# Transpose of the last normalised token chunk moved from the tensor engine to block DMAs and vector transposes in the lead-in

A Trainium2 kernel in Tile, reviewed for correctness before it was run.

## The reference

~~~python
import numpy as np
import jax
import jax.numpy as jnp
def _softmax(x, axis=-1):
    return jax.nn.softmax(x, axis=axis)
def _gelu(x):
    return jax.nn.gelu(x, approximate=True)
def _silu(x):
    return jax.nn.silu(x)
def _sigmoid(x):
    return jax.nn.sigmoid(x)
def _layernorm(x, axis=-1, eps=1e-05):
    m = jnp.mean(x, axis=axis, keepdims=True)
    v = jnp.var(x, axis=axis, keepdims=True)
    return (x - m) / jnp.sqrt(v + eps)
def _scatter_add(tgt, idx, src, axis=0):
    return tgt.at[idx].add(src)
def _segment_sum(src, seg, n):
    return jax.ops.segment_sum(src, seg, n)
kernel_name = 'mk_prb_d1_jaxref_r8_60bc6a'
def setup_inputs(seed: int=0):
    np.random.seed(seed)
    _w = jnp.asarray
    def _L0_attn_setup():
        import jax, jax.numpy as jnp
        import numpy as np
        H = 16
        D = 128
        key = jax.random.key(seed)
        k1, k2, k3 = jax.random.split(key, 3)
        B, S, dim = (2, 256, 256)
        x = jax.random.normal(k1, (B, S, dim), dtype=jnp.float32)
        Wqkv = jax.random.normal(k2, ((H + 2 * H) * D, dim), dtype=jnp.float32) * 0.02
        Wout = jax.random.normal(k3, (dim, H * D), dtype=jnp.float32) * 0.02
        return {'x': x, 'Wqkv': Wqkv, 'Wout': Wout}
    _L0_attn_in = _L0_attn_setup()
    def _L0_ffn_setup():
        import jax, jax.numpy as jnp
        import numpy as np
        EPS = 1e-08
        def _quantize(w):
            gamma = jnp.mean(jnp.abs(w))
            return jnp.clip(jnp.round(w / (gamma + EPS)), -1.0, 1.0)
        def _bitlinear(x, w):
            return jnp.matmul(x, _quantize(w).T)
        key = jax.random.key(seed)
        k1, k2, k3, k4 = jax.random.split(key, 4)
        d, h = (256, 704)
        x = jax.random.normal(k1, (4, 256, d), dtype=jnp.float32)
        w1 = jax.random.normal(k2, (h, d), dtype=jnp.float32)
        w2 = jax.random.normal(k3, (h, d), dtype=jnp.float32)
        w3 = jax.random.normal(k4, (d, h), dtype=jnp.float32)
        return {'x': x, 'w1': w1, 'w2': w2, 'w3': w3}
    _L0_ffn_in = _L0_ffn_setup()
    _d = {'L0_attn_x': _L0_attn_in['x'], 'L0_attn_Wqkv': _L0_attn_in['Wqkv'], 'L0_attn_Wout': _L0_attn_in['Wout'], 'L0_ffn_w1': _L0_ffn_in['w1'], 'L0_ffn_w2': _L0_ffn_in['w2'], 'L0_ffn_w3': _L0_ffn_in['w3']}
    _x0 = _d['L0_attn_x']
    _d['L0_attn_x'] = jax.random.normal(jax.random.fold_in(jax.random.key(seed), 1), (1, 2048, 256), dtype=_x0.dtype)
    del _x0
    return _d
def reference(L0_attn_x, L0_attn_Wqkv, L0_attn_Wout, L0_ffn_w1, L0_ffn_w2, L0_ffn_w3):
    def _L0_attn_ref(x, Wqkv, Wout):
        import jax, jax.numpy as jnp
        import numpy as np
        H = 16
        D = 128
        B, S, _ = x.shape
        qkv = jnp.einsum('bsd,ed->bse', x, Wqkv)
        qkv = qkv.reshape(B, S, 3 * H, D)
        q = qkv[:, :, :H]
        k = qkv[:, :, H:2 * H]
        v = qkv[:, :, 2 * H:]
        logits = jnp.einsum('bqhd,bkhd->bhqk', q, k) * D ** (-0.5)
        w = jax.nn.softmax(logits.astype(jnp.float32), axis=-1).astype(logits.dtype)
        out = jnp.einsum('bhqk,bkhd->bqhd', w, v).reshape(B, S, H * D)
        return jnp.einsum('bse,de->bsd', out, Wout)
    def _L0_ffn_ref(x, w1, w2, w3):
        import jax, jax.numpy as jnp
        import numpy as np
        EPS = 1e-08
        def _quantize(w):
            gamma = jnp.mean(jnp.abs(w))
            return jnp.clip(jnp.round(w / (gamma + EPS)), -1.0, 1.0)
        def _bitlinear(x, w):
            return jnp.matmul(x, _quantize(w).T)
        x1 = _bitlinear(x, w1)
        x2 = _bitlinear(x, w2)
        hidden = jax.nn.sigmoid(x1) * x2
        return _bitlinear(hidden, w3)
    x = L0_attn_x
    xn = _layernorm(x, axis=-1)
    x = x + _L0_attn_ref(xn, L0_attn_Wqkv, L0_attn_Wout) + _L0_ffn_ref(xn, L0_ffn_w1, L0_ffn_w2, L0_ffn_w3)
    return x
_drawn_inputs = setup_inputs
def setup_inputs(seed=0):
    import zlib
    import numpy as np
    out = dict(_drawn_inputs(seed))
    spreads = {}
    factors = {'L0_attn_Wqkv': 8.0, 'L0_attn_Wout': 8.0}
    for name, (base, spread) in spreads.items():
        noise = np.random.default_rng([zlib.crc32(name.encode()), seed]).standard_normal(out[name].shape)
        drawn = base * np.exp(spread * noise) if base else spread * noise
        out[name] = jnp.asarray(drawn.astype(out[name].dtype))
    for name, factor in factors.items():
        out[name] = (out[name] * factor).astype(out[name].dtype)
    return out
~~~

## The kernel before

This version passed the check below.

~~~python
from contextlib import ExitStack
import concourse.bass as bass
import concourse.tile as tile
from concourse import mybir
from concourse.masks import make_identity
from concourse._compat import with_exitstack
F32 = mybir.dt.float32
F32R = mybir.dt.float32r
AF = mybir.ActivationFunctionType
ALU = mybir.AluOpType
AX = mybir.AxisListType
LN_EPS = 1e-05
Q_EPS = 1e-08
@with_exitstack
def layernorm_attention_bitffn_kernel(
    ctx: ExitStack,
    tc: tile.TileContext,
    x: bass.AP,
    wqkvT: bass.AP,
    woutT: bass.AP,
    w1T: bass.AP,
    w2T: bass.AP,
    w3T: bass.AP,
    out: bass.AP,
):
    nc = tc.nc
    P = 128
    S, DM = x.shape
    FF = w1T.shape[1]
    D = P
    HD = woutT.shape[0]
    H = HD // D
    KC = DM // P
    QB = 512
    NB = S // QB
    TB = QB // P
    NKT = S // P
    KQ = NKT // TB
    HALF = S // 2
    FC = -(-FF // P)
    G = 2
    SCALE = D ** -0.5
    LEAD = TB + 2
    const = ctx.enter_context(tc.tile_pool(name="const", bufs=1))
    wpool = ctx.enter_context(tc.tile_pool(name="wpool", bufs=1))
    kvpool = ctx.enter_context(tc.tile_pool(name="kvpool", bufs=2))
    small = ctx.enter_context(tc.tile_pool(name="small", bufs=4))
    ps_s = ctx.enter_context(tc.tile_pool(name="ps_s", bufs=3, space=bass.MemoryType.PSUM))
    ps_av = ctx.enter_context(tc.tile_pool(name="ps_av", bufs=1, space=bass.MemoryType.PSUM))
    ps_m = ctx.enter_context(tc.tile_pool(name="ps_m", bufs=1, space=bass.MemoryType.PSUM))
    ident = const.tile([P, P], F32, tag="ident", name="ident")
    make_identity(nc, ident)
    xnT = const.tile([P, KC, S], F32, tag="xnT", name="xnT")
    weights = {}
    lead_in = True
    def load_weights(g: int, what: str, queue=nc.sync):
        if what == "o":
            w = wpool.tile([P, G, DM], F32, tag="wvo", name=f"wo{g}")
            src = woutT[g * G * D : (g + 1) * G * D, :].rearrange("(h p) e -> p h e", p=P)
        else:
            tag = "wvo" if what == "v" else f"w{what}"
            w = wpool.tile([P, KC, G * D], F32, tag=tag, name=f"w{what}{g}")
            lo = "qkv".index(what) * HD + g * G * D
            src = wqkvT[:, lo : lo + G * D].rearrange("(c p) e -> p c e", p=P)
        queue.dma_start(w, src)
        weights[g, what] = w
    banks = []
    def bank(shape, name: str):
        pool, tag = ((ps_m, "m"), (ps_av, "av"))[len(banks) % 2] if lead_in else (ps_m, "m")
        banks.append(name)
        return pool.tile(shape, F32, tag=tag, name=name)
    kTs, qTs, vs = {}, {}, {}
    xnT_k = xnT.rearrange("p d (k j r) -> p d j k r", j=P // 32, r=32)
    def k_piece(h: int, c: int):
        if c == 0:
            kTs[h] = kvpool.tile([P, S], F32, tag="kT", name=f"kT{h}")
        w = weights[h // G, "k"]
        pm = bank([P, QB], f"pk{h}_{c}")
        for d in range(KC):
            nc.tensor.matmul(
                pm, w[:, d, bass.ts(h % G, D)], xnT_k[:, d, c],
                start=(d == 0), stop=(d == KC - 1),
            )
        nc.scalar.copy(kTs[h][:, bass.ts(c, QB)], pm)
    def q_piece(h: int, c: int):
        w = weights[h // G, "q"]
        pm = bank([P, QB], f"pq{h}_{c}")
        for d in range(KC):
            nc.tensor.matmul(
                pm, w[:, d, bass.ts(h % G, D)], xnT[:, d, bass.ts(c, QB)],
                start=(d == 0), stop=(d == KC - 1),
            )
        qT = kvpool.tile([P, QB], F32, tag="qT", name=f"qT{h}_{c}", bufs=NB + 2)
        nc.scalar.activation(qT, pm, AF.Copy, scale=SCALE)
        qTs[h, c] = qT
    ws, ts = {}, {}
    def weight_sums(h: int):
        wk, wq = (weights[h // G, i][:, :, bass.ts(h % G, D)] for i in "kq")
        w = wpool.tile([P, 4, D], F32, tag="ws", name=f"ws{h}")
        add, sub = ALU.add, ALU.subtract
        nc.gpsimd.tensor_tensor(w[:, 0], wq[:, 0], wq[:, 1], add)
        nc.gpsimd.tensor_tensor(w[:, 1], w[:, 0], wk[:, 0], sub)
        nc.gpsimd.tensor_tensor(w[:, 2], wk[:, 0], wq[:, 0], sub)
        nc.gpsimd.tensor_tensor(w[:, 3], wk[:, 1], w[:, 1], sub)
        ws[h] = w
    def x_sums(c: int):
        t = apool.tile([P, 4, QB], F32, tag=f"t{c}", name=f"t{c}", bufs=1)
        x00, x10 = (xnT[:, d, bass.ts(c, QB)] for d in range(KC))
        x01, x11 = (xnT[:, d, bass.ts(c + 1, QB)] for d in range(KC))
        for i, (a, b) in enumerate(((x01, x00), (x11, t[:, 0]), (x11, x01), (x10, t[:, 1]))):
            nc.gpsimd.tensor_tensor(t[:, i], a, b, ALU.subtract)
        ts[c] = t
    def fast_product(h: int, b: int, i: int, second: bool):
        c = b // 2 * 2
        wk, wq = (weights[h // G, i][:, :, bass.ts(h % G, D)] for i in "kq")
        w, t = ws[h], ts[c]
        x00, x10 = (xnT[:, d, bass.ts(c, QB)] for d in range(KC))
        x11 = xnT[:, 1, bass.ts(c + 1, QB)]
        lhs, rhs = {
            (0, 0): ((wk[:, 0], x00), (w[:, 1], t[:, 1])),
            (0, 1): ((w[:, 2], t[:, 2]), (wq[:, 1], t[:, 3])),
            (1, 0): ((w[:, 0], t[:, 0]), (w[:, 3], x11)),
            (1, 1): ((wk[:, 1], x10),),
        }[b % 2, i][second]
        pm = ps_m.tile([P, QB], F32, tag="m", name=f"pw{h}_{b}_{i}_{int(second)}")
        nc.tensor.matmul(pm, lhs, rhs, start=True, stop=True)
        return pm
    def fast_read(h: int, b: int, i: int, second: bool, pm):
        c = b // 2 * 2
        if (b % 2, i) == (0, 0):
            if not second:
                if c == 0:
                    kTs[h] = kvpool.tile([P, S], F32, tag="kT", name=f"kT{h}")
                for j in range(2):
                    qTs[h, c + j] = kvpool.tile(
                        [P, QB], F32, tag="qT", name=f"qT{h}_{c + j}", bufs=NB + 2
                    )
        k0, k1 = (
            kTs[h].rearrange("p (j k r) -> p k j r", j=P // 32, r=32)[:, j * TB : (j + 1) * TB]
            for j in (c, c + 1)
        )
        q0, q1 = qTs[h, c], qTs[h, c + 1]
        pk = pm.rearrange("p (k j r) -> p k j r", j=P // 32, r=32)
        def q_sum(q, base):
            nc.vector.scalar_tensor_tensor(q, pm, SCALE, base, ALU.mult, ALU.add)
        def k_sum(k, base):
            nc.vector.tensor_tensor(k, pk, base, ALU.add)
        if (b % 2, i) == (0, 0):
            if not second:
                nc.vector.tensor_copy(k0, pk)
            else:
                k_sum(k1, k0)
        elif (b % 2, i) == (0, 1):
            if not second:
                q_sum(q1, q0)
            else:
                q_sum(q0, q1)
        elif (b % 2, i) == (1, 0):
            if not second:
                q_sum(q1, q1)
            k_sum(k1, k1)
        else:
            k_sum(k0, k0)
    def fast_scaled(h: int, b: int):
        c = b // 2 * 2
        k1 = kTs[h].rearrange("p (j k r) -> p k j r", j=P // 32, r=32)[:, (c + 1) * TB : (c + 2) * TB]
        q0 = qTs[h, c].rearrange("p (k j r) -> p k j r", j=P // 32, r=32)
        nc.vector.tensor_scalar(q0, k1, SCALE, None, ALU.mult)
    NV = NKT // 2
    osums = const.tile([P, 2, DM // P, QB], F32, tag="osums", name="osums")
    o3 = const.tile([P, 3, QB], F32, tag="o3", name="o3")
    rinvs = [
        [const.tile([P, 32], F32, tag=f"r{i}{j}", name=f"r{i}{j}") for j in range(2)]
        for i in range(2)
    ]
    def v_piece(g: int, i: int):
        w = weights[g, "v"]
        pm = bank([P, 2, G * D], f"pv{g}_{i}")
        for j in range(2):
            for d in range(KC):
                nc.tensor.matmul(
                    pm[:, j, :], xnT[:, d, bass.ts(2 * i + j, P)], w[:, d, :],
                    start=(d == 0), stop=(d == KC - 1),
                )
        for j in range(G):
            k = v_place(g * G + j, 2 * i)
            nc.scalar.copy(v_tile(g * G + j)[:, k : k + 2], pm[:, :, bass.ts(j, D)])
    def v_tile(h: int):
        if h == 1:
            return osums.rearrange("p b e (k d) -> p (b e k) d", d=D)
        if h not in vs:
            vs[h] = kvpool.tile([P, NKT, D], F32, tag="v", name=f"v{h}", bufs=3)
        return vs[h]
    def v_place(h: int, k: int):
        return (k + NKT // 2) % NKT if h == 1 else k
    def v_sums(g: int):
        wv = weights[g, "v"]
        sums_of(wv[:, :, D:], wv[:, :, :D], f"wvs{g}")
    def sums_of(k, q, name: str):
        w = wpool.tile([P, 4, D], F32, tag="wx", name=name)
        nc.gpsimd.tensor_tensor(w[:, 0], q[:, 0], q[:, 1], ALU.add)
        nc.gpsimd.tensor_tensor(w[:, 1], w[:, 0], k[:, 0], ALU.subtract)
        nc.gpsimd.tensor_tensor(w[:, 2], k[:, 0], q[:, 0], ALU.subtract)
        nc.gpsimd.tensor_tensor(w[:, 3], k[:, 1], w[:, 1], ALU.subtract)
        wxs[name] = w
    def fast_v_product(g: int, m: int, second: bool):
        half, m = divmod(m, NB)
        wv, w, t = weights[g, "v"], wxs[f"wvs{g}"], ts[2 * half]
        x00, x10 = (xnT[:, d, bass.ts(2 * half, QB)] for d in range(KC))
        x11 = xnT[:, 1, bass.ts(2 * half + 1, QB)]
        lhs, rhs = (
            ((wv[:, 0, D:], x00), (w[:, 1], t[:, 1])),
            ((w[:, 2], t[:, 2]), (wv[:, 1, :D], t[:, 3])),
            ((w[:, 0], t[:, 0]), (w[:, 3], x11)),
            ((wv[:, 1, D:], x10),),
        )[m][second]
        pm = ps_m.tile([P, QB], F32, tag="m", name=f"pvw{g}_{half}_{m}_{int(second)}")
        nc.tensor.matmul(pm, lhs, rhs, start=True, stop=True)
        return pm
    def v_half(h: int, half: int):
        return v_tile(h)[:, half * NKT // 2 : (half + 1) * NKT // 2]
    def fast_v_read(g: int, m: int, second: bool, pm):
        half, m = divmod(m, NB)
        q, k = (
            v_half(g * G + i, half).rearrange("p k d -> p (k d)").rearrange(
                "p (j k r) -> p k j r", j=P // 32, r=32
            )
            for i in range(G)
        )
        k0, k1, q0, q1 = k[:, :TB], k[:, TB:], q[:, :TB], q[:, TB:]
        pm = pm.rearrange("p (k j r) -> p k j r", j=P // 32, r=32)
        if (m, second) == (0, False):
            nc.vector.tensor_copy(k0, pm)
            return
        todo = {
            (0, True): ((k1, k0),), (1, False): ((q1, k1),), (1, True): ((q0, q1),),
            (2, False): ((q1, q1), (k1, k1)), (2, True): ((k1, k1),), (3, False): ((k0, k0),),
        }[m, second]
        for o, i in todo:
            nc.vector.tensor_tensor(o, pm, i, ALU.add)
    def v_exchanged(h: int, half: int):
        v = v_half(h, half).rearrange("p k d -> p (k d)")
        for j in range(P // 32):
            for q in range(P // 32):
                nc.gpsimd.dma_start(
                    v_part[q // 2][bass.ts(j, 32), bass.ts(q % 2, S // 8)],
                    v[bass.ts(q, 32), bass.ts(j, S // 8)],
                )
    def v_transposed(h: int, half: int):
        v = v_half(h, half).rearrange("p k (q r) -> p q k r", r=32)
        for u in range(2):
            nc.vector.transpose(
                v[:, 2 * u : 2 * u + 2], v_part[u].rearrange("p (q k r) -> p q k r", q=2, r=32)
            )
    wxs, v_part = {}, [xnT[:, 0, bass.ts(c, QB)] for c in (1, 3)]
    ppool = ctx.enter_context(tc.tile_pool(name="ppool", bufs=2))
    front = ExitStack()
    fw = front.enter_context(tc.tile_pool(name="ffw", bufs=1))
    ys = [fw.tile([P, TB, DM], F32, tag=f"y{c}", name=f"y{c}") for c in range(NB)]
    away = ctx.enter_context(tc.tile_pool(name="away", bufs=1, space=bass.MemoryType.DRAM))
    yds = [away.tile([P, DM // P, QB], F32, tag=f"yd{c}", name=f"yd{c}") for c in range(NB)]
    ods = [
        [away.tile([P, QB], F32, tag=f"od{h}_{c}", name=f"od{h}_{c}") for c in range(NB)]
        for h in range(2 * G)
    ]
    rds = [away.tile([TB, P], F32, tag=f"rd{i}", name=f"rd{i}") for i in range(2)]
    def loads(fraw):
        def load_x(c: int, lo: int, hi: int, queue):
            queue.dma_start(
                ys[c][:, lo:hi],
                x[c * QB + lo * P : c * QB + hi * P, :].rearrange("(t p) d -> p t d", p=P),
            )
        load_x(0, 0, 1, nc.sync)
        load_x(0, 1, 2, nc.scalar)
        load_weights(0, "v")
        load_x(0, 2, TB, nc.scalar)
        load_x(1, 0, 2, nc.sync)
        load_x(1, 2, TB, nc.scalar)
        load_weights(0, "q")
        load_x(2, 0, TB, nc.sync)
        load_x(3, 0, TB, nc.sync)
        raw = []
        for i, src in enumerate((w1T, w2T)):
            w = fraw.tile([P, KC, FF], F32, tag=f"w{i}", name=f"w{i}s")
            nc.sync.dma_start(w, src.rearrange("(c p) f -> p c f", p=P))
            raw.append(w)
        w = fraw.tile([P, FC, DM], F32, tag="w2", name="w2s")
        whole = FF // P
        rest = FF - whole * P
        if rest:
            nc.gpsimd.memset(w[:LAST, whole, :], 0.0)
        nc.sync.dma_start(
            w[:, :whole, :], w3T[: whole * P, :].rearrange("(c p) e -> p c e", p=P)
        )
        if rest:
            nc.sync.dma_start(w[LAST:, whole, :], w3T[whole * P :, :])
        raw.append(w)
        load_weights(0, "k")
        return raw
    xns = {}
    def normalized(fraw, c: int, t0: int = 0, t1: int = TB):
        y = ys[c]
        m = t1 - t0
        mv = fraw.tile([P, m, 2], F32, tag=f"mv{m}", name=f"mv{c}_{t0}", bufs=2)
        for t in range(t0, t1):
            st = fraw.tile([P, 6], F32, tag="st", name=f"st{c}_{t}", bufs=4)
            nc.vector.bn_stats(st, y[:, t, :])
            nc.vector.bn_aggr(mv[:, t - t0, :], st)
        ve = fraw.tile([P, m], F32, tag=f"ve{m}", name=f"ve{c}_{t0}", bufs=2)
        nc.vector.tensor_scalar(ve, mv[:, :, 1], LN_EPS, None, ALU.add)
        sd = fraw.tile([P, m], F32, tag=f"sd{m}", name=f"sd{c}_{t0}", bufs=2)
        nc.scalar.activation(sd, ve, AF.Sqrt)
        r0 = fraw.tile([P, m], F32, tag=f"r0{m}", name=f"r0{c}_{t0}", bufs=2)
        nc.vector.reciprocal(r0, sd)
        e0 = fraw.tile([P, m], F32, tag=f"e0{m}", name=f"e0{c}_{t0}", bufs=2)
        nc.vector.scalar_tensor_tensor(e0, ve, -0.5, r0, ALU.mult, ALU.mult)
        nc.vector.tensor_tensor(e0, e0, r0, ALU.mult)
        rstd = fraw.tile([P, m], F32, tag=f"rstd{m}", name=f"rstd{c}_{t0}", bufs=2)
        nc.vector.scalar_tensor_tensor(rstd, e0, 1.5, r0, ALU.add, ALU.mult)
        if t0 == 0:
            xns[c] = fraw.tile([P, TB, DM], F32, tag="xn", name=f"xn{c}")
        for t in range(t0, t1):
            nc.vector.tensor_scalar(
                xns[c][:, t, :], y[:, t, :], mv[:, t - t0, 0:1], rstd[:, t - t0 : t - t0 + 1],
                ALU.subtract, ALU.mult,
            )
    def turned(c: int, t0: int = 0, t1: int = TB):
        pt = ps_s.tile([P, KC, QB], F32, tag="s", name=f"pxn{c}_{t0}")
        for d in range(KC):
            for t in range(t0, t1):
                nc.tensor.transpose(
                    pt[:, d, bass.ts(t - t0, P)], xns[c][:, t, bass.ts(d, P)], ident
                )
        m = (t1 - t0) * P
        nc.scalar.copy(xnT[:, :, c * QB + t0 * P : c * QB + t0 * P + m], pt[:, :, :m])
    LAST = P - FF % P
    ones = fw.tile([P, P], F32, tag="ones", name="ones")
    quantized, pgs, asums = {}, [], []
    def magnitude(fraw, i: int, w):
        wf = w.rearrange("p c f -> p (c f)")
        scratch = fraw.tile([P, FC * DM], mybir.dt.bfloat16, tag="abs", name=f"abs{i}")
        asum = fraw.tile([P, 1], F32, tag=f"asum{i}", name=f"asum{i}")
        nc.scalar.activation(scratch[:, : wf.shape[1]], wf, AF.Abs, accum_out=asum)
        asums.append(asum)
    def magnitude_of_all(i: int):
        if i == 0:
            pgs.append(ps_s.tile([P, 2, QB], F32, tag="s", name="pg"))
        nc.tensor.matmul(pgs[0][:, 0, i : i + 1], ones, asums[i], start=True, stop=True)
    def quantize(fraw, i: int, w):
        wf = w.rearrange("p c f -> p (c f)")
        pos = fraw.tile([P, 1], F32, tag=f"pos{i}", name=f"pos{i}")
        neg = fraw.tile([P, 1], F32, tag=f"neg{i}", name=f"neg{i}")
        nc.vector.tensor_scalar(
            pos, pgs[0][:, 0, i : i + 1], 0.5 / (FF * DM), 0.5 * Q_EPS, ALU.mult, ALU.add
        )
        nc.vector.tensor_scalar(neg, pos, -1.0, None, ALU.mult)
        low = fraw.tile([P, FC * DM], F32, tag="low", name=f"low{i}")
        lo = low[:, : wf.shape[1]]
        nc.vector.tensor_scalar(lo, wf, neg, None, ALU.is_lt)
        lo = lo.rearrange("p (c f) -> p c f", c=w.shape[1])
        if i == 0:
            quantized["last"] = fw.tile([P, KC, P], F32R, tag="wlast", name="wlast")
        whole = FF // P * P if i < 2 else w.shape[2]
        wq = fw.tile([P, w.shape[1], whole], F32R, tag=f"w{i}q", name=f"w{i}q")
        parts = [(wq, 0, whole)]
        if i < 2:
            parts.append((quantized["last"][:, :, i * LAST : (i + 1) * LAST], whole, FF))
        for o, f0, f1 in parts:
            nc.vector.scalar_tensor_tensor(
                o, w[:, :, f0:f1], pos, lo[:, :, f0:f1], ALU.is_gt, ALU.subtract
            )
        quantized[i] = wq
    xs, hids, yTs = {}, {}, {}
    assert 2 * (FF % P) == P
    def halved(high, low, full):
        nc.scalar.copy(high, full)
        nc.vector.tensor_tensor(low, full, high, ALU.subtract)
    def halved_x(c: int):
        xs[c] = [
            fw.tile([P, KC, QB], F32R, tag=f"x{i}", name=f"x{i}{c}", bufs=2) for i in "hl"
        ]
        halved(xs[c][0], xs[c][1], xnT[:, :, bass.ts(c, QB)])
    def hidden(fp, c: int, f: int):
        ph = ps_s.tile([P, 2, QB], F32, tag="s", name=f"ph{c}_{f}")
        todo = [(d, i) for i in (1, 0) for d in range(KC)]
        if f == FC - 1:
            ws = [quantized["last"]]
        else:
            ws = [quantized[j][:, :, bass.ts(f, P)] for j in range(2)]
        for j, w in enumerate(ws):
            for d, i in todo:
                nc.tensor.matmul(
                    ph[:, j, :], w[:, d], xs[c][i][:, d],
                    start=((d, i) == todo[0]), stop=((d, i) == todo[-1]),
                )
        p0 = LAST if f == FC - 1 else 0
        sg = fp.tile([P, QB], F32, tag="sg", name=f"sg{c}_{f}", bufs=2)
        nc.scalar.activation(sg[p0:], ph[: P - p0, 0, :], AF.Sigmoid)
        nc.vector.tensor_tensor(sg[p0:], sg[p0:], ph[p0:, len(ws) - 1, :], ALU.mult)
        hid = [fp.tile([P, QB], F32R, tag=f"hid{i}", name=f"hid{i}{c}_{f}", bufs=4) for i in "hl"]
        halved(hid[0][p0:], hid[1][p0:], sg[p0:])
        hids[c, f] = hid
    def summed(fp, c: int, f: int):
        p0 = LAST if f == FC - 1 else 0
        if f == 0:
            yTs[c] = [
                (ps_m, ps_av)[e].tile([P, QB], F32, tag=("m", "av")[e], name=f"pf{c}_{e}")
                for e in range(DM // P)
            ]
        hid = hids.pop((c, f))
        for e in range(DM // P):
            for i in (1, 0):
                nc.tensor.matmul(
                    yTs[c][e], quantized[2][p0:, f, bass.ts(e, P)], hid[i][p0:],
                    start=(f == 0 and i == 1), stop=(f == FC - 1 and i == 0),
                )
        if f == FC - 1:
            yT = fp.tile([P, DM // P, QB], F32, tag="yT", name=f"yT{c}", bufs=1)
            for e in range(DM // P):
                nc.scalar.copy(
                    yT[:, e].rearrange("p (j t r) -> p t j r", t=TB, r=32),
                    yTs[c][e].rearrange("p (t j r) -> p t j r", t=TB, r=32),
                )
            nc.sync.dma_start(yds[c], yT)
    with tc.manual_schedule():
        nc.gpsimd.memset(ones, 1.0)
        for i in range(2):
            nc.gpsimd.memset(rinvs[i][0], 0.0)
        idle = ps_s.tile([P, 2, QB], F32, tag="s", name="idle")
        for i in range(20):
            nc.tensor.transpose(idle[:, i % 2, :P], ident, ident)
        with tc.tile_pool(name="fraw", bufs=1) as fraw:
            raw = loads(fraw)
            normalized(fraw, 0, 0, 2)
            turned(0, 0, 2)
            normalized(fraw, 0, 2, TB)
            v_piece(0, 0)
            turned(0, 2, TB)
            normalized(fraw, 1)
            q_piece(0, 0)
            v_piece(0, 1)
            turned(1, 0, 2)
            turned(1, 2, TB)
            normalized(fraw, 2)
            magnitude(fraw, 0, raw[0])
            v_piece(0, 2)
            q_piece(0, 1)
            magnitude_of_all(0)
            v_piece(0, 3)
            turned(2, 0, 2)
            turned(2, 2, TB)
            normalized(fraw, 3)
            quantize(fraw, 0, raw[0])
            magnitude(fraw, 1, raw[1])
            v_piece(0, 4)
            q_piece(0, 2)
            magnitude_of_all(1)
            turned(3)
            quantize(fraw, 1, raw[1])
            magnitude(fraw, 2, raw[2])
            v_piece(0, 5)
            k_piece(0, 0)
            magnitude_of_all(2)
            halved_x(0)
            quantize(fraw, len(raw) - 1, raw[-1])
        k_piece(0, 1)
        fp = front.enter_context(tc.tile_pool(name="ffn", bufs=2))
        chunks = [(c, f) for c in range(NB) for f in range(FC)]
        for i, (c, f) in enumerate(chunks):
            hidden(fp, c, f)
            if f == 2 and c + 1 < NB:
                halved_x(c + 1)
            if i < 2:
                k_piece(0, i + 2)
            else:
                summed(fp, *chunks[i - 2])
        warm = small.tile([P, 1], F32, tag="warm", name="warm", bufs=1)
        nc.scalar.activation(warm, ident[:, 0:1], AF.Exp)
    NQ = P // 32
    SP_DMAS = 10
    blocks = [(h, b) for h in range(H) for b in range(NB)]
    sums, exps, parts, pTs, avs, rbs = {}, {}, {}, {}, {}, {}
    def scores(v: int, late=None):
        n, t = divmod(v, TB)
        h, b = blocks[n]
        halves, ps = [], []
        mx = small.tile([P, 2], F32, tag="mx", name=f"mx{v}")
        for i in range(2):
            s = ps_s.tile([P, HALF], F32, tag="s", name=f"s{v}_{i}")
            for j in range(HALF // QB):
                nc.tensor.matmul(
                    s[:, bass.ts(j, QB)], qTs[h, b][:, bass.ts(t, P)],
                    kTs[h][:, i * HALF + j * QB : i * HALF + (j + 1) * QB],
                    start=True, stop=True,
                )
            nc.vector.tensor_reduce(mx[:, i : i + 1], s, AX.X, ALU.max)
            halves.append(s)
        nm = small.tile([P, 1], F32, tag="nm", name=f"nm{v}")
        nc.vector.tensor_reduce(nm, mx, AX.X, ALU.max, negate=True)
        if t == 0:
            sums[n] = small.tile([P, TB, 2], F32, tag="sum", name=f"sum{n}")
        if late:
            late()
        for i, s in enumerate(halves):
            p = ppool.tile([P, HALF], F32, tag="p", name=f"p{v}_{i}", bufs=4)
            nc.scalar.activation(
                p, s, AF.Exp, bias=nm, accum_out=sums[n][:, t, i : i + 1],
            )
            ps.append(p)
        exps[v] = ps
    def exchanged(v: int):
        ps = exps.pop(v)
        parts[v] = [
            ppool.tile([P, 2, S // NQ], F32, tag=f"part{i}", name=f"part{v}_{i}") for i in range(2)
        ]
        todo = [(j + 2 * a, g + 2 * i) for a in range(2) for i in range(2) for j in range(2) for g in range(2)]
        for m, (j, g) in enumerate(todo):
            queue = nc.sync if m < SP_DMAS else nc.scalar
            if v > len(blocks) * TB - 3:
                queue = (nc.sync, nc.scalar)[m % 2]
            queue.dma_start(
                parts[v][g // 2][bass.ts(j, 32), g % 2, :],
                ps[j // 2][bass.ts(g, 32), bass.ts(j % 2, S // NQ)],
            )
    def inverses(n: int):
        if n >= NBK - NB:
            r = small.tile([P, TB], F32, tag="rlast", name=f"rlast{n}")
            nc.vector.tensor_tensor(r, sums[n][:, :, 0], sums[n][:, :, 1], ALU.add)
            nc.vector.reciprocal(r, r)
            rbs[n] = r
            return
        ri, riT = rinvs[n % 2]
        nc.vector.tensor_tensor(ri[:, :TB], sums[n][:, :, 0], sums[n][:, :, 1], ALU.add)
        nc.vector.reciprocal(ri[:, :TB], ri[:, :TB])
        nc.vector.transpose(riT, ri)
        for j in range(P // 32):
            nc.gpsimd.dma_start(
                rds[n % 2][:, bass.ts(j, 32)], riT[32 * j : 32 * j + TB, :]
            )
    def spread(n: int):
        if n < NBK - NB:
            nc.gpsimd.dma_start(oT, rds[n % 2].rearrange("t p -> (t p)").partition_broadcast(P))
            rbs[n] = oT
    def transposed(v: int):
        n, t = divmod(v, TB)
        if t == 0:
            pTs[n] = apool.tile([P, TB, NQ, S // NQ], F32, tag="pT", name=f"pT{n}")
        for i, part in enumerate(parts.pop(v)):
            nc.vector.transpose(pTs[n][:, t, 2 * i : 2 * i + 2], part)
    def weighted(n: int, k: int, part=None):
        h, b = blocks[n]
        t0, t1 = (0, TB) if part is None else (part * TB // 2, (part + 1) * TB // 2)
        if k == 0:
            pool, tag = (ps_s, "s") if part == 0 else (ps_av, "av")
            avs[n] = pool.tile([P, QB], F32, tag=tag, name=f"av{n}_{t0}")
        av = avs[n][:, : (t1 - t0) * P]
        nc.tensor.matmul(
            av, v_tile(h)[:, v_place(h, k), :],
            pTs[n][:, t0:t1].rearrange("p t g (k q) -> p (t g) k q", q=32)[:, :, k, :],
            start=(k == 0), stop=(k == NKT - 1),
        )
        if k == NKT - 1:
            m = 1 if part == 1 else t1 - t0
            for t in range(t0, t1, m):
                o, a = oT[:, t * P : (t + m) * P], av[:, (t - t0) * P : (t - t0 + m) * P]
                if n < NBK - NB:
                    nc.vector.tensor_tensor(o, a, rbs[n][:, t * P : (t + m) * P], ALU.mult)
                else:
                    nc.vector.tensor_copy(o, a)
    def put_away(n: int):
        h, b = blocks[n]
        nc.gpsimd.dma_start(ods[h % (2 * G)][b], oT)
    def o_fetched(g: int, pair: int, i: int, head: int, c: int):
        nc.gpsimd.dma_start(o3[:, i], ods[(g * G + head) % (2 * G)][2 * pair + c])
    def y_moved(pair: int, c: int, back: bool):
        y, yd = osums[:, c], yds[2 * pair + c]
        nc.gpsimd.dma_start(*((yd, y) if back else (y, yd)))
    def o_difference(i: int, a: int, b: int):
        nc.gpsimd.tensor_tensor(o3[:, i], o3[:, a], o3[:, b], ALU.subtract)
    def o_moved(g: int, i: int, t: int):
        pair, more = i // 2, i == 1
        at = i % 2, t
        if at == (0, 0):
            o_difference(1, 2, 1)
            y_moved(pair, 0, False)
        elif at == (0, 1):
            o_difference(0, 1, 0)
        elif at == (0, 2):
            o_fetched(g, pair, 2, 1, 0)
        elif at == (1, 0):
            o_difference(2, 2, 1)
            if more:
                o_fetched(g, 1, 0, 0, 0)
        elif at == (1, 1):
            y_moved(pair, 1, True)
        elif at == (1, 2):
            if more:
                y_moved(1, 1, False)
                o_fetched(g, 1, 1, 0, 1)
            else:
                y_moved(pair, 0, True)
        elif at == (1, 3) and more:
            y_moved(pair, 0, True)
            o_fetched(g, 1, 2, 1, 1)
            o_difference(1, 1, 0)
    def o_begun(g: int, i: int, t: int):
        at = i, t
        if at == (6, 2):
            o_fetched(g, 0, 0, 0, 0)
        elif at == (6, 3):
            o_fetched(g, 0, 1, 0, 1)
        elif at == (7, 1):
            o_difference(1, 1, 0)
        elif at == (7, 2):
            o_fetched(g, 0, 2, 1, 1)
        if at == ((6, 3) if g else (7, 2)):
            y_moved(0, 1, False)
    def o_parts(g: int, m: int):
        w = weights[g, "o"]
        k, q = w[:, :, :P], w[:, :, P:]
        s = wxs[f"wos{g}"]
        k0, k1, q0, q1 = (0, 0), (1, 0), (0, 1), (1, 1)
        return (
            ((s[:, 0], 1, (k1, q1)), (s[:, 3], 2, (k1,))),
            ((k[:, 0], 0, (k1, q1, k0, q0)),),
            ((s[:, 2], 0, (q0, q1)), (k[:, 1], 2, (k0,))),
            ((s[:, 1], 1, (k1, q0, q1)), (q[:, 1], 2, (q0,))),
        )[m % NB]
    def fast_o_product(g: int, m: int, second: bool):
        lhs, i, _ = o_parts(g, m)[second]
        pm = ps_m.tile([P, QB], F32, tag="m", name=f"pow{g}_{m}_{int(second)}")
        nc.tensor.matmul(pm, lhs, o3[:, i], start=True, stop=True)
        return pm
    def fast_o_read(g: int, m: int, second: bool, pm):
        pm = pm.rearrange("p (t j r) -> p t j r", t=TB, r=32)
        for c, e in o_parts(g, m)[second][2]:
            y = osums[:, c, e].rearrange("p (j t r) -> p t j r", t=TB, r=32)
            nc.vector.tensor_tensor(y, pm, y, ALU.add)
    sofar = {}
    def turning_back(b: int):
        for i in range(P // 32):
            part = v_part[i // 2][:, bass.ts(i % 2, DM)].rearrange("p (e q) -> p e q", q=P)
            for j in range(P // 32):
                nc.gpsimd.dma_start(
                    part[bass.ts(j, 32)], yds[b][bass.ts(i, 32), :, bass.ts(j, P)]
                )
    def turned_back(b: int):
        if b % 2 == 0:
            tag, bufs = (("v", 3), ("kT", 2))[b // 2]
            y = kvpool.tile([P, S], F32, tag=tag, name=f"ya{b}", bufs=bufs)
            y = y.rearrange("p (b t d) -> p b t d", b=2, d=DM)
            sofar[b], sofar[b + 1] = y[:, 0], y[:, 1]
        yv = sofar[b].rearrange("p t (e i s) -> p i e t s", e=DM // P, s=32)
        for i in range(P // 32):
            part = v_part[i // 2][:, bass.ts(i % 2, DM)]
            nc.vector.transpose(
                yv[:, i], part.rearrange("p (e t r) -> p e t r", t=TB, r=32)
            )
        for u in range(2):
            nc.gpsimd.dma_start(
                v_part[u].rearrange("p (t d) -> p t d", d=DM),
                x[b * QB + 2 * u * P : b * QB + 2 * (u + 1) * P, :].rearrange(
                    "(t p) d -> p t d", p=P
                ),
            )
    def x_added(b: int):
        for u in range(2):
            y = sofar[b][:, 2 * u : 2 * u + 2]
            nc.gpsimd.tensor_tensor(
                y, v_part[u].rearrange("p (t d) -> p t d", d=DM), y, ALU.add
            )
    def opened(b: int, u: int, pool=ps_m, tag: str = "m"):
        pm = pool.tile([P, 2, DM], F32, tag=tag, name=f"pp{b}_{u}")
        for j in range(2):
            nc.tensor.matmul(
                pm[:, j], o3[:, b % 2, bass.ts(2 * u + j, P)], weights[H // G - 1, "o"][:, 0, :],
                start=True, stop=True,
            )
        y = sofar[b][:, 2 * u : 2 * u + 2]
        nc.vector.tensor_tensor(y, pm, y, ALU.add)
    def projected(n: int, u: int, pool=ps_m, tag: str = "m"):
        b = blocks[n][1]
        y = sofar[b]
        m = 1 if n == NBK - 1 and u else 2
        pms = []
        for j in range(2):
            t = 2 * u + j
            if j % m == 0:
                pm = pool.tile([P, m, DM], F32, tag=tag, name=f"po{n}_{u}_{j}")
            pms.append(pm[:, j % m, :])
            nc.tensor.matmul(
                pms[j], oT[:, bass.ts(t, P)], weights[H // G - 1, "o"][:, 1, :],
                start=True, stop=True,
            )
        for j in range(2):
            t = 2 * u + j
            nc.vector.scalar_tensor_tensor(
                y[:, t, :], pms[j], rbs[n][:, t : t + 1], y[:, t, :], ALU.mult, ALU.add
            )
            if j or n == NBK - 1:
                t0 = t if n == NBK - 1 else t - 1
                queue = nc.scalar if n == NBK - 1 and j else nc.sync
                (queue if n > NBK - 3 else nc.gpsimd).dma_start(
                    out[b * QB + t0 * P : b * QB + (t + 1) * P, :].rearrange(
                        "(t p) d -> p t d", p=P
                    ),
                    y[:, t0 : t + 1, :],
                )
    NBK = len(blocks)
    GB = G * NB
    first = {
        1: [("v", 0, NV - 1), ("k", 1, 0)], 2: [("k", 1, 1), ("q", 0, NB - 1)],
        3: [("k", 1, 2), ("q", 1, 0)], 4: [("k", 1, 3), ("q", 1, 1)],
        5: [("q", 1, 2), ("v", 0, NV - 2)],
    }
    made = {p for todo in first.values() for p in todo}
    def between(n: int, t: int):
        g, i = divmod(n, GB)
        last = NBK - NB
        how = {
            (5, 0): (v_exchanged, 0, 0), (5, 2): (v_transposed, 0, 0), (6, 1): (v_transposed, 1, 0),
            (7, 0): (v_exchanged, 0, 1), (7, 2): (v_transposed, 0, 1),
        }.get((i, t))
        if t == 0:
            if 0 < n <= last:
                put_away(n - 1)
        if t == 1:
            spread(n)
            if i == NB - 1 and g + 1 < H // G:
                load_weights(g + 1, "v", nc.gpsimd)
            elif i == GB - 1 and n < last or n == last - 1:
                load_weights(g, "o", nc.gpsimd)
        if g and i < NB:
            o_moved(g - 1, i, t)
        elif n < last:
            o_begun(g, i, t)
        if how and g + 1 < H // G:
            how[0]((g + 1) * G + how[1], how[2])
        if n >= last - 1 and t == (1 if n < last else 2):
            b = n + 1 - last
            nc.gpsimd.dma_start(o3[:, b % 2], ods[(H - 2) % (2 * G)][b])
        if g and (i, t) == (0, 1):
            v_transposed(g * G + 1, 1)
        if t == 2:
            if i == GB - 1 and n < last:
                wo = weights[g, "o"]
                sums_of(wo[:, :, :P], wo[:, :, P:], f"wos{g}")
            if i in (5, 7) and g + 1 < H // G:
                v_exchanged((g + 1) * G + 1, i // 2 - 2)
        if t == 3:
            if i == NB - 1 and g + 1 < H // G:
                v_sums(g + 1)
        b, r = divmod(n * TB + t - ((last - 2) * TB + 1), TB)
        if r == 0 and 0 < b <= NB:
            x_added(b - 1)
        if r == 0 and 0 <= b < NB:
            turning_back(b)
        if r == 2 and 0 <= b < NB:
            turned_back(b)
    with tc.manual_schedule():
        for u in range(-LEAD, (NBK - 1) * TB):
            n, t = divmod(u, TB)
            v = u + LEAD
            lead_in = u < 0
            more = v < NBK * TB
            h, b = blocks[v // TB] if more else (H, 0)
            seven = 2 <= h + 1 < H and v % TB < 2
            hi = h + 1, b, v % TB
            product, read, twice = fast_product, fast_read, (b % 2, v % TB) != (1, 1)
            g, i = divmod(n, GB)
            if n >= NB and t < 2:
                i, j = divmod(i, NB)
                j = 2 * j + t
                if not i:
                    seven, hi = True, (g - 1, j)
                    product, read, twice = fast_o_product, fast_o_read, j % NB != 1
                elif g + 1 < H // G:
                    seven, hi = True, (g + 1, j)
                    product, read, twice = fast_v_product, fast_v_read, j % NB != NB - 1
            pms = []
            def beside():
                if v == 0:
                    for c, f in chunks[-2:]:
                        summed(fp, c, f)
                if seven:
                    pms.append(product(*hi, False))
                    read(*hi, False, pms[0])
            if more:
                scores(v, late=beside)
            if lead_in:
                for what, hg, i in first.get(v, ()):
                    {"q": q_piece, "k": k_piece, "v": v_piece}[what](hg, i)
                if v == 1:
                    front.close()
                    apool = ctx.enter_context(tc.tile_pool(name="apool", bufs=2))
                    oT = apool.tile([P, QB], F32, tag="oT", name="oT", bufs=1)
                    for c in range(0, NB, 2):
                        x_sums(c)
            elif t == 1 and n > NBK - NB:
                projected(n - 1, 0)
            if n >= NBK - NB and t in (0, 3):
                opened(n - NBK + NB, t // 3, *((ps_m, "m") if more else (ps_s, "s")))
            if h == 0:
                if v % TB == 0 and ("k", 1, b) not in made:
                    k_piece(1, b)
                elif v % TB == 1 and ("q", 1, b) not in made:
                    q_piece(1, b)
            if b == NB - 1 and h + 2 < H:
                if h % G == 0 and v % TB in (0, 2):
                    load_weights(h // G + 1, "qk"[v % TB // 2], nc.gpsimd)
                if v % TB == 3:
                    weight_sums(h + 2)
            first_of_pair = product is fast_product and (b % 2, v % TB) == (0, 0)
            twice = seven and twice
            ahead = KQ // 2 if first_of_pair else KQ - 1
            if u >= 0:
                for k in range(t * KQ, t * KQ + ahead):
                    weighted(n, k)
            if twice:
                pms.append(product(*hi, True))
            if t == 2 and -1 <= n < NBK - 1:
                inverses(n + 1)
            if v > 1 and v - 2 < NBK * TB - 2:
                transposed(v - 2)
            if twice:
                read(*hi, True, pms[1])
            if seven and first_of_pair:
                fast_scaled(h + 1, b)
            if more and t != TB - 1:
                exchanged(v)
            if u >= 0:
                for k in range(t * KQ + ahead, (t + 1) * KQ):
                    weighted(n, k)
            if more and t == TB - 1:
                exchanged(v)
            if v == NBK * TB + 1:
                transposed(v - 3)
                transposed(v - 2)
            if t == 2 and n > NBK - NB:
                projected(n - 1, 1)
            if u >= 0:
                between(n, t)
        n = NBK - 1
        for k in range(NKT):
            weighted(n, k, 0)
            if k in (KQ - 1, 3 * KQ - 1):
                projected(n - 1, k // (2 * KQ), ps_s, "s")
            elif k == 2 * KQ - 1:
                opened(NB - 1, 0, ps_s, "s")
        for k in range(NKT):
            weighted(n, k, 1)
            if k == KQ - 1:
                opened(NB - 1, 1, ps_s, "s")
                projected(n, 0, ps_m, "m")
        projected(n, 1, ps_s, "s")
def kernel(**inputs):
    import numpy as _np
    import concourse.bacc as _bacc
    import concourse.tile as _tile
    from concourse import mybir as _mybir
    from concourse.bass_utils import run_bass_kernel_spmd as _run
    x = _np.asarray(inputs["L0_attn_x"])
    laid = {
        "x": x.reshape(x.shape[1:]),
        "wqkvT": _np.asarray(inputs["L0_attn_Wqkv"]).T,
        "woutT": _np.asarray(inputs["L0_attn_Wout"]).T,
        "w1T": _np.asarray(inputs["L0_ffn_w1"]).T,
        "w2T": _np.asarray(inputs["L0_ffn_w2"]).T,
        "w3T": _np.asarray(inputs["L0_ffn_w3"]).T,
    }
    nc = _bacc.Bacc("TRN2", target_bir_lowering=False, num_devices=1)
    arrays, args = {}, []
    for name, a in laid.items():
        a = _np.ascontiguousarray(a)
        arrays[f"in_{name}_dram"] = a
        args.append(
            nc.dram_tensor(
                f"in_{name}_dram", a.shape, _mybir.dt.from_np(a.dtype), kind="ExternalInput"
            ).ap()
        )
    args.append(
        nc.dram_tensor(
            "out_0_dram", laid["x"].shape, _mybir.dt.from_np(x.dtype), kind="ExternalOutput"
        ).ap()
    )
    with _tile.TileContext(nc) as tc:
        layernorm_attention_bitffn_kernel(tc, *args)
    r = _run(nc, [arrays], core_ids=[0])
    return r.results[0]["out_0_dram"].reshape(x.shape)
~~~

## The change

The lead-in transposes the last 512 normalised tokens into `xnT` without tensor-engine transposes, a PSUM slot or a scalar-engine evacuation. `normalized` writes that chunk in a quarter-major layout, so sixteen DMAs on two queues can exchange 32-partition blocks with contiguous 1 KiB rows. Four vector-engine 32x32 block transposes then finish the turn straight into `xnT`. The exchange buffers borrow the `part0` and `part1` slots of `ppool`, which are idle until attention starts.

~~~diff
--- before.py
+++ after.py
@@ -319,11 +319,39 @@
         nc.vector.scalar_tensor_tensor(rstd, e0, 1.5, r0, ALU.add, ALU.mult)
         if t0 == 0:
             xns[c] = fraw.tile([P, TB, DM], F32, tag="xn", name=f"xn{c}")
         for t in range(t0, t1):
+            xn, yt = xns[c][:, t, :], y[:, t, :]
+            if c == NB - 1:
+                xn = quarters(xns[c])[:, :, t]
+                yt = yt.rearrange("p (e j s) -> p j e s", j=P // 32, s=32)
             nc.vector.tensor_scalar(
-                xns[c][:, t, :], y[:, t, :], mv[:, t - t0, 0:1], rstd[:, t - t0 : t - t0 + 1],
+                xn, yt, mv[:, t - t0, 0:1], rstd[:, t - t0 : t - t0 + 1],
                 ALU.subtract, ALU.mult,
+            )
+    def quarters(xn):
+        return xn.rearrange("p t d -> p (t d)").rearrange(
+            "p (j t e s) -> p j t e s", j=P // 32, t=TB, s=32
+        )
+    lasts = []
+    def last_moved():
+        src = quarters(xns[NB - 1])
+        for i in range(2):
+            lasts.append(ppool.tile([P, 2, S // 4], F32, tag=f"part{i}", name=f"xpart{i}"))
+        for i in range(P // 32):
+            for j in range(P // 32):
+                (nc.sync, nc.gpsimd)[j % 2].dma_start(
+                    lasts[i // 2][bass.ts(j, 32), i % 2, : TB * KC * 32],
+                    src[bass.ts(i, 32), j].rearrange("p t e s -> p (t e s)"),
+                )
+    def last_turned():
+        xv = xnT[:, :, (NB - 1) * QB :].rearrange("p e (t i r) -> p i t e r", t=TB, r=32)
+        for i in range(P // 32):
+            nc.vector.transpose(
+                xv[:, i],
+                lasts[i // 2][:, i % 2, : TB * KC * 32].rearrange(
+                    "p (t e s) -> p t e s", t=TB, s=32
+                ),
             )
     def turned(c: int, t0: int = 0, t1: int = TB):
         pt = ps_s.tile([P, KC, QB], F32, tag="s", name=f"pxn{c}_{t0}")
         for d in range(KC):
@@ -449,21 +477,22 @@
             v_piece(0, 3)
             turned(2, 0, 2)
             turned(2, 2, TB)
             normalized(fraw, 3)
+            last_moved()
             quantize(fraw, 0, raw[0])
             magnitude(fraw, 1, raw[1])
             v_piece(0, 4)
             q_piece(0, 2)
             magnitude_of_all(1)
-            turned(3)
             quantize(fraw, 1, raw[1])
             magnitude(fraw, 2, raw[2])
             v_piece(0, 5)
             k_piece(0, 0)
             magnitude_of_all(2)
             halved_x(0)
             quantize(fraw, len(raw) - 1, raw[-1])
+            last_turned()
         k_piece(0, 1)
         fp = front.enter_context(tc.tile_pool(name="ffn", bufs=2))
         chunks = [(c, f) for c in range(NB) for f in range(FC)]
         for i, (c, f) in enumerate(chunks):
~~~

## The check

The check is the build for the chip, then a run in the instruction-level simulator with its race detector on. The run must end, and the outputs must be finite and agree with the reference within bounds. The ways it can end:

A. it passes
B. a data race: two accesses to the same memory (SBUF, PSUM or DRAM) that nothing orders, a PSUM bank conflict among them
C. a semaphore race: a wait that different increments can meet, or an increment or clear that is not ordered with a wait and can change what the wait sees
D. deadlock or hang: instructions wait on each other for ever, whether the build finds the cycle, the simulator stops, or the run times out
E. NaN or inf turns up in an output or on the way
F. wrong values: finite, but they differ from the reference by more than the check allows
G. a read of memory that was never written or still holds another tile's data, or an access out of bounds
H. the build refuses the kernel: no space, an operand or instruction that the hardware rules do not allow, or a check of the builder such as low-precision accumulation
I. the chip stops the program with an error

## The review, before the run

**Order of writes and reads of `xnT` (least trusted).** Columns 1536 to 2047 of `xnT` used to be written by `turned(3)`, which stood before `v_piece(0, 5)` and `k_piece(0, 0)`. In the lead-in they are now written only by `last_turned()`, the last call in the `fraw` block. Each reader in between has to be checked.

- `v_piece(0, 4)` and `v_piece(0, 5)` read `xnT[:, d, bass.ts(2 * i + j, P)]`. The highest token is 12*128-1 = 1535, so both stay in chunks 0 to 2.
- `q_piece(0, 2)` reads columns 1024 to 1535, and `halved_x(0)` reads columns 0 to 511. Both are safe.
- `k_piece(0, 0)` reads `xnT_k[:, d, c]`, where `xnT_k = xnT.rearrange("p d (k j r) -> p d j k r", j=P // 32, r=32)`. Here index `c` selects `j`, not a contiguous chunk. With S = 2048, k runs 0 to 15, so the operand is columns k*128 + 0..31 for all sixteen k. For k = 12 to 15 these are 1536..1567, 1664..1695, 1792..1823 and 1920..1951, all in the last chunk.

So `k_piece(0, 0)` needs 128 columns per `d` that nothing has written when it is issued. `last_turned()` comes later in the program. Tile therefore sees no producer for those bytes and at most makes the later transposes wait for the matmul (write after read). No semaphore can repair this, because the order in the code is itself wrong.

`xnT` is a `const` tile with one slot and no earlier tenant, so the bytes are untouched and the simulator holds NaN there. If that read were let through, the matmul would put NaN in 128 of the 512 columns of `pk0_0`. `nc.scalar.copy` would carry them to columns 384..511 of `kTs[0]`, and every score row of head 0 would then include them. `k_piece(0, 1)` and the later pieces stand after `last_turned()` and are safe.

**Layout.** `quarters` stores element (t, e, j, s) at j*256 + t*64 + e*32 + s. `yt` is permuted to `p j e s`, and both sides are [128, 4, 2, 32]. The DMA puts token t*128+32i+r, feature e*128+32j+s at partition 32j+r, offset (t e s). The block transpose swaps r and s, and `xv[:, i]` is `xnT[32j+s, e, t*128+32i+r]`. This is correct. `turned_back` already uses the same form of transpose.

**Exchange buffers.** `lasts` has the shape and tags of the later `parts` tiles (`[P, 2, S // 4]`, `S // NQ` = 512), so `ppool` does not grow. Only 256 of 512 columns per half are written, and only those are read. The attention tiles take the slots under Tile's release tracking.

**`xns[3]`.** The single `xn` slot waits for the transposes of chunk 2 and is released after the sixteen DMAs. Closing `fraw` and reusing it for `ffn` is ordered by those accesses.

**Deadlock.** The vector engine waits in `last_turned()` for DMAs that depend only on `normalized(fraw, 3)`, and for the earlier matmuls that read `xnT`. `quantize` waits on `magnitude_of_all`, which does not depend on `last_turned()`. There is no cycle.

**PSUM.** One `ps_s` tile fewer is allocated. The `pg` slot and the `m`/`av` alternation keep their order.

**Race detector.** The early read and the late write are ordered read first, so no unordered pair arises.

**Build rules.** Access patterns have at most three free dimensions, all operands start at partition 0 or a multiple of 32, and DMA rows are contiguous. Nothing here is likely to be refused.

The first failure is the read of unwritten `xnT` columns by `k_piece(0, 0)`. It may be reported as the uninitialised read itself or as the NaN it yields.

A 3%, B 2%, C 1%, D 2%, E 32%, F 3%, G 55%, H 2%, I 0%

Forecast: G

## The result

The version read memory that it had not written, or went out of bounds.

~~~text
RuntimeError: Attempt to read data for sbuf tensor xnT_81 (id: 7) accessed memory that's partially uninitialized
~~~

## Why

The fault is a producer moved behind one of its readers. In the version before, `turned(3)` filled columns 1536 to 2047 of `xnT` ahead of `k_piece(0, 0)`. The change deletes that call and writes the same columns in `last_turned()`, which stands after `quantize(fraw, len(raw) - 1, raw[-1])`. `k_piece(0, 0)` stays where it was, several calls earlier.

The piece index looks like a token chunk but is not one. `k_piece` takes its moving operand from `xnT_k[:, d, c]`, and `xnT_k = xnT.rearrange("p d (k j r) -> p d j k r", j=P // 32, r=32)`. The index `c` therefore picks `j`, one 32-column strip out of every 128-column block of the sequence. For `c` = 0 the operand is columns k*128 to k*128 + 31 for k = 0 to 15.

At the point where `k_piece(0, 0)` is issued, chunks 0, 1 and 2 have been written, which are columns 0 to 1535 and so k = 0 to 11. The strips of k = 12 to 15 are 1536..1567, 1664..1695, 1792..1823 and 1920..1951. That leaves 4 * 32 = 128 of the 512 operand columns unwritten for each `d`, and 384 written. The tool message names `xnT` and says "partially uninitialized", which fits an operand that is three quarters written.

No semaphore could have put this right. Tile derives its waits from accesses in program order. When the matmul is traced, those columns have no earlier write, so it gets no wait on their account. What this order adds is a write-after-read wait: the first transpose of `last_turned()` (`i` = 0), which writes the same four strips, waits for the matmuls of `k_piece(0, 0)`.

The other readers of `xnT` before `last_turned()` stay out of the last chunk. `v_piece(0, 5)` ends at column 1535, `q_piece(0, 2)` at 1535, and `halved_x(0)` at 511. `k_piece(0, 1)` also reads strips of the last chunk, but it is issued after `last_turned()`.

The lines of the new transpose are not the cause: `quarters`, the sixteen DMAs in `last_moved()`, and the four `nc.vector.transpose` calls. The destination view of `last_turned()` covers all 4 * 4 * 2 * 32 = 1024 elements per partition of the last chunk, so it leaves no hole for later readers.

No repair is shown. A small one is to move `k_piece(0, 0)` to just after `last_turned()` (not run). The piece then has a producer for all sixteen strips. It remains between `v_piece(0, 5)` and `k_piece(0, 1)` in the sequence of `bank` calls, so the alternation of the `m` and `av` banks does not change. `last_turned()` depends on nothing that `k_piece(0, 0)` makes, so reading the code shows no new cycle. This would cure the fault rather than silence the check, because the matmul would then read the columns that `last_turned()` writes. Moving `last_turned()` ahead of `k_piece(0, 0)` would cure it too (not run). What either order costs in time is not shown.

The message does not name the reading instruction. That it was the first matmul of `k_piece(0, 0)` follows from the code, since no other call reads the last chunk before it is written. Whether the rest of the new path gives correct values is not settled, because the run stopped here.

## On a chip

It would do harm on a chip: the matmul would read whatever bytes SBUF held there, and columns 384 to 511 of `kTs[0]`, and with them the attention of head 0, would be wrong with nothing in the program to notice. This rests on the code, which orders the read before the write; no run on a chip is shown.

## The review in hindsight

The review was right in cause and letter. The deciding step was to expand the index instead of reading it as a chunk number: "Here index `c` selects `j`, not a contiguous chunk." Listing the columns for k = 12 to 15 then placed four strips in the last chunk, and comparing the positions of `k_piece(0, 0)` and `last_turned()` settled the order.

It also separated this from a race, with the remark that Tile sees no producer and would only hold the later transposes back. It argued against B, which it gave 2%, on the ground that the two accesses are ordered, though the wrong way round. It left open whether the read itself or a resulting NaN would be reported first, and gave the read the larger chance, which is what the tool reported.

## What to carry to other kernels

When a change moves a producer later, list every reader between its old place and its new one, and work out the columns each reader touches through its rearranged view. An index such as `c` in a view whose axes have been permuted may stride over the whole tensor, so a "piece 0" can need the last chunk. Tile orders conflicting accesses to the same bytes as the code writes them: a read placed before its write gets no wait for that write, and the write merely waits for the read.
